# A change to a kernel

A Trainium2 kernel in Tile for eight cores. Each change is traced through the code before it is run; then its result is given, and at the end why.

## The inputs

From the reference program:

~~~python
kernel_name = 'mk_xattn_ffn_d1_seqx_r4_bf0003'
~~~

The reference program's inputs, by name, type and shape, before any split over the cores:

~~~text
x: bfloat16 [32, 112, 256]
ctx_768: bfloat16 [32, 375, 192]
L0_xattn_Wq: bfloat16 [256, 512]
L0_xattn_Wk: bfloat16 [192, 512]
L0_xattn_Wv: bfloat16 [192, 512]
L0_xattn_Wout: bfloat16 [512, 256]
L0_xattn_bout: bfloat16 [256]
L0_ffn_Wr: bfloat16 [256, 8]
L0_ffn_rb: bfloat16 [8]
L0_ffn_W1: bfloat16 [8, 256, 512]
L0_ffn_W2: bfloat16 [8, 512, 256]
L0_ffn_W3: bfloat16 [8, 256, 512]
L0_ffn_Ws1: bfloat16 [256, 512]
L0_ffn_Ws2: bfloat16 [512, 256]
L0_ffn_Ws3: bfloat16 [256, 512]
~~~

## The kernel

This version passes the check below.

~~~python
import concourse.bass as bass
import concourse.tile as tile
from concourse import mybir
from concourse import replica_groups as rg
from concourse import dve_ops
from concourse.masks import make_identity, make_upper_triangular
BF = mybir.dt.bfloat16
F32 = mybir.dt.float32
HF = mybir.dt.float16
ACT = mybir.ActivationFunctionType
ALU = mybir.AluOpType
AX = mybir.AxisListType
NB, T, D, S, C, H, DH = 4, 112, 256, 375, 192, 8, 64
J = 125
TOK = NB * T
E, HID = 8, 512
HT = 2 * T
BIG = 3.0e38
NMIN = 32
ETS = mybir.EngineType
GENG = [ETS.PE, ETS.Activation, ETS.DVE, ETS.Pool]
SHARD = ("core_a", "core_b", "hbm")
def input_shard_spec():
    return {"x": (SHARD, None, None), "ctx_768": (SHARD, None, None)}
def kernel(tc, ins, outs):
    nc = tc.nc
    x_in, ctx_in = ins["x"], ins["ctx_768"]
    out = outs[0]
    with tc.sbuf_pool(name="const", bufs=1) as cp, tc.sbuf_pool(name="work", bufs=3) as wp:
        x = cp.tile([T, NB, D], BF, name="x")
        ctx = cp.tile([J, NB, 3, C], BF, name="ctx")
        wq = cp.tile([128, 2, 512], BF, name="wq")
        wk = cp.tile([128, 512], BF, name="wk")
        wk2 = cp.tile([128, 512], BF, name="wk2")
        wv = cp.tile([128, 512], BF, name="wv")
        wv2 = cp.tile([128, 512], BF, name="wv2")
        wo = cp.tile([128, 4, D], BF, name="wo")
        cr = ctx_in[:, :, :].rearrange("b (p r) c -> p b r c", r=3)
        nc.sync.dma_start(out=ctx[:, 0:1], in_=cr[:, 0:1])
        xr = x_in[:, :, :].rearrange("b t d -> t b d")
        nc.scalar.dma_start(out=x[:, 0:2], in_=xr[:, 0:2])
        nc.sync.dma_start(out=wk[:], in_=ins["L0_xattn_Wk"][0:128, :])
        nc.scalar.dma_start(out=wk2[0:64], in_=ins["L0_xattn_Wk"][128:C, :])
        nc.sync.dma_start(out=wv[:], in_=ins["L0_xattn_Wv"][0:128, :])
        nc.sync.dma_start(out=wv2[0:64], in_=ins["L0_xattn_Wv"][128:C, :])
        nc.scalar.dma_start(out=wq[:], in_=ins["L0_xattn_Wq"][:, :].rearrange("(k p) n -> p k n", p=128))
        nc.sync.dma_start(out=ctx[:, 1:2], in_=cr[:, 1:2])
        nc.scalar.dma_start(out=x[:, 2:4], in_=xr[:, 2:4])
        nc.sync.dma_start(out=ctx[:, 2:4], in_=cr[:, 2:4])
        bout = cp.tile([T, D], BF, name="bout")
        rb = cp.tile([T, E], BF, name="rb")
        wr = cp.tile([128, 2, E], BF, name="wr")
        nc.sync.dma_start(out=bout[:], in_=ins["L0_xattn_bout"][:].unsqueeze(0).to_broadcast([T, D]))
        nc.sync.dma_start(out=rb[:], in_=ins["L0_ffn_rb"][:].unsqueeze(0).to_broadcast([T, E]))
        nc.sync.dma_start(out=wr[:], in_=ins["L0_ffn_Wr"][:, :].rearrange("(k p) n -> p k n", p=128))
        nc.sync.dma_start(out=wo[:], in_=ins["L0_xattn_Wout"][:, :].rearrange("(k p) n -> p k n", p=128))
        ident = cp.tile([128, 128], BF, name="ident")
        w1 = cp.tile([128, 9, 2, HID], BF, name="w1")
        w3 = cp.tile([128, 9, 2, HID], BF, name="w3")
        w2 = cp.tile([128, 9, 4, D], BF, name="w2")
        nc.sync.dma_start(out=w1[:, 8], in_=ins["L0_ffn_Ws1"][:, :].rearrange("(k p) n -> p k n", p=128))
        nc.sync.dma_start(out=w3[:, 8], in_=ins["L0_ffn_Ws3"][:, :].rearrange("(k p) n -> p k n", p=128))
        nc.sync.dma_start(out=w2[:, 8], in_=ins["L0_ffn_Ws2"][:, :].rearrange("(k p) n -> p k n", p=128))
        for e in range(E):
            nc.sync.dma_start(out=w1[:, e], in_=ins["L0_ffn_W1"][e, :, :].rearrange("(k p) n -> p k n", p=128))
            nc.sync.dma_start(out=w3[:, e], in_=ins["L0_ffn_W3"][e, :, :].rearrange("(k p) n -> p k n", p=128))
            nc.sync.dma_start(out=w2[:, e], in_=ins["L0_ffn_W2"][e, :, :].rearrange("(k p) n -> p k n", p=128))
        idh = cp.tile([128, 128], HF, name="idh")
        mhalf = cp.tile([T, NB], F32, name="mhalf")
        qT = cp.tile([128, 4, TOK], HF, name="qT")
        kT = cp.tile([128, 4, NB, S], HF, name="kT")
        v = cp.tile([J, NB, 3, H, DH + 1], HF, name="v")
        ctxT = cp.tile([128, NB, 2, 3, J], BF, name="ctxT")
        xb = cp.tile([T, NB, D], F32, name="xb")
        oT = cp.tile([128, NB, 4, T], HF, name="oT")
        x1 = cp.tile([T, NB, D], F32, name="x1")
        xnT = cp.tile([128, 2, TOK], HF, name="xnT")
        x2T = cp.tile([128, 2, TOK], HF, name="x2T")
        mv = cp.tile([T, 2, NB, 2], F32, name="mv")
        rz = cp.tile([T, NB, 2, 4], F32, name="rz")
        rs = cp.tile([T, 2, NB], F32, name="rs")
        def ln_stats(src, i, b):
            st = wp.tile([T, 6], F32, name="bnst")
            nc.vector.bn_stats(out=st[:], in_=src)
            nc.vector.bn_aggr(out=mv[:, i, b, :], in_=st[:])
        def ln_rstd(i, lo, hi):
            nc.vector.tensor_scalar(out=rs[:, i, lo:hi], in0=mv[:, i, lo:hi, 1], scalar1=1e-5, scalar2=None, op0=ALU.add)
            nc.gpsimd.tensor_tensor(out=rs[:, i, lo:hi], in0=rs[:, i, lo:hi], in1=mhalf[:, 0:hi - lo], op=ALU.pow)
        def ln_apply(dst, src, i, b):
            nc.vector.tensor_scalar(out=dst, in0=src, scalar1=mv[:, i, b, 0:1], scalar2=rs[:, i, b:b + 1], op0=ALU.subtract, op1=ALU.mult)
        xn = cp.tile([T, NB, D], HF, name="xn")
        x2 = cp.tile([128, NB, D], HF, name="x2")
        yT = [cp.tile([128, 2, 704], BF, name=f"yT{i}") for i in range(2)]
        mine = cp.tile([T, NB, D], BF, name="mine")
        every = cp.tile([T, NB, 8, D], BF, name="every")
        orr = out[:, :, :].rearrange("(r b) t d -> t b r d", r=8)
        zz = cp.tile([128, 512], BF, name="zz")
        lt = cp.tile([T, T], BF, name="lt")
        ones = cp.tile([T, 128], BF, name="ones")
        iota1 = cp.tile([128, 256], BF, name="iota1")
        iota8 = cp.tile([T, E], F32, name="iota8")
        slots = cp.tile([T, 2 * HT], HF, name="slots")
        exs = [cp.tile([J, 3, 2, 4, 128], BF, name=f"ex{i}") for i in range(2)]
        class Half:
            pass
        ybuf = [cp.tile([128, 2, 256], BF, name=f"ye{i}") for i in range(5)]
        hs = []
        for i in range(2):
            q = Half()
            q.i, q.b0, q.t0 = i, 2 * i, i * HT
            q.rkm = cp.tile([128, 2, E], F32, name=f"rkm{i}")
            q.ns, q.offv = {}, {}
            q.sp = [nc.tensor.shape_register(i * E + e) for e in range(E)]
            q.sa = [nc.scalar.shape_register(i * E + e) for e in range(E)]
            q.sv = [nc.vector.shape_register(i * E + e) for e in range(E)]
            q.sw = [nc.vector.shape_register(16 + i * E + e) for e in range(E)]
            hs.append(q)
        A, B = hs
        with tc.psum_pool(name="ps", bufs=4) as pp:
            def consts():
                for t in exs:
                    nc.gpsimd.memset(t[:, :, :, :, T:128], 0.0)
                nc.gpsimd.memset(v[:, :, :, :, DH:DH + 1], 1.0)
                nc.gpsimd.tensor_tensor(out=xb[:], in0=x[:], in1=bout[:].unsqueeze(1).to_broadcast([T, NB, D]), op=ALU.add)
                nc.gpsimd.memset(x2[96:128], 0.0)
                nc.gpsimd.memset(ones[:], 1.0)
                make_upper_triangular(nc, lt[:], val=1.0, diag=False)
                nc.gpsimd.iota(iota1[:], pattern=[[1, 256]], base=1, channel_multiplier=0, allow_small_or_imprecise_dtypes=True)
                nc.gpsimd.iota(iota8[:], pattern=[[1, E]], base=0, channel_multiplier=0, allow_small_or_imprecise_dtypes=True)
                nc.gpsimd.iota(slots[:], pattern=[[1, 2 * HT]], base=0, channel_multiplier=0, allow_small_or_imprecise_dtypes=True)
                for q in hs:
                    nc.gpsimd.memset(q.rkm[:], 0.0)
                for t in ybuf:
                    nc.gpsimd.memset(t[:], 0.0)
            def load_ctx(b, eng="v"):
                pt = pp.tile([128, 2, 3, 128], BF, name="mm")
                for r in range(3):
                    nc.tensor.transpose(pt[:, 0, r, 0:J], ctx[:, b, r, 0:128], ident[:J, :J])
                for r in range(3):
                    nc.tensor.transpose(pt[:, 1, r, 0:J], ctxd(b)[:, r], ident[:J, :J])
                evac(eng, ctxT[:, b], pt[:, :, :, 0:J])
            def evac(eng, out, in_):
                (nc.scalar.copy if eng == "a" else nc.vector.tensor_copy)(out=out, in_=in_)
            def ctxd(b):
                return yT[b % 2][0:J, 0, 0:384].rearrange("p (r c) -> p r c", r=3)
            def dup_ctx(b, eng):
                eng.tensor_copy(out=ctxd(b).rearrange("p r (g c) -> p r g c", g=2), in_=ctx[:, b, :, 128:C].unsqueeze(2).to_broadcast([J, 3, 2, 64]))
            def kbanks(b):
                banks[b, 0] = [pp.tile([128, S], F32, name="mm") for _ in range(4)]
            def vbanks(b, tag="mm"):
                if tag == "mm":
                    banks[b, 1] = [pp.tile([J, 512], F32, name="mm") for _ in range(3)]
                else:
                    vtiles[:] = [pp.tile([J, 2, 512], F32, name="s", bufs=2) for _ in range(2)]
                    banks[b, 1] = [t[:, g] for t in vtiles for g in range(2)]
            def k128(b, m, eng=None):
                first = eng is None
                nc.tensor.matmul(banks[b, 0][m][:, 0:S], wk[:, m * 128:(m + 1) * 128], ctxT[:, b, 0].rearrange("p r j -> p (r j)"), start=first, stop=not first)
                if eng:
                    evac(eng, kT[:, m, b, :], banks[b, 0][m][:, 0:S])
            def k64(b, engs=None):
                first = engs is None
                for i in range(2):
                    for g in range(2):
                        m, gs = 2 * i + g, slice(g * 64, (g + 1) * 64)
                        nc.tensor.matmul(banks[b, 0][m][:, 0:S], wk2[gs, m * 128:(m + 1) * 128], ctxT[gs, b, 1].rearrange("p r j -> p (r j)"), start=first, stop=not first)
                    for m in (2 * i, 2 * i + 1):
                        if engs:
                            evac(engs[m], kT[:, m, b, :], banks[b, 0][m][:, 0:S])
            def vpart(b, i):
                return (2, (i - 2) * 256, 256) if b == 0 and i > 1 else (i, 0, 512)
            def vevac(b, i, eng):
                r, c0, n = vpart(b, i)
                evac(eng, v[:, b, r, c0 // DH:(c0 + n) // DH, 0:DH], banks[b, 1][i][:, 0:n].rearrange("p (h d) -> p h d", d=DH))
            def v128(b, i, eng=None):
                r, c0, n = vpart(b, i)
                first = eng is None
                nc.tensor.matmul(banks[b, 1][i][:, 0:n], ctxT[:, b, 0, r, :], wv[:, c0:c0 + n], start=first, stop=not first)
                if eng:
                    vevac(b, i, eng)
            def v64(b, first=True):
                for i in range(len(banks[b, 1])):
                    r, c0, n = vpart(b, i)
                    gs = slice((i % 2) * 64, (i % 2) * 64 + 64)
                    nc.tensor.matmul(banks[b, 1][i][:, 0:n], ctxT[gs, b, 1, r, :], wv2[gs, c0:c0 + n], start=first, stop=not first)
            def qtrans(h):
                pt = pp.tile([128, 2, HT], HF, name="mm")
                for b in range(2):
                    for k in range(2):
                        nc.tensor.transpose(pt[:, k, b * T:(b + 1) * T], xn[:, 2 * h + b, k * 128:(k + 1) * 128], idh[:T, :T])
                nc.vector.tensor_copy(out=xnT[:, :, h * HT:(h + 1) * HT], in_=pt[:])
            def qproj(h, m, eng):
                hs_ = slice(h * HT, (h + 1) * HT)
                pq = pp.tile([128, HT], F32, name="mm")
                for k in range(2):
                    nc.tensor.matmul(pq[:], wq[:, k, m * 128:(m + 1) * 128], xnT[:, k, hs_], start=k == 0, stop=k == 1)
                (nc.scalar.copy if eng == "a" else nc.vector.tensor_copy)(out=qT[:, m, hs_], in_=pq[:])
            def scores(b, r):
                ex = exs[b % 2]
                if 1:
                    s = pp.tile([J, 2, 512], F32, name="s", bufs=2)
                    for m in range(4):
                        for g in range(2):
                            nc.tensor.matmul(s[:, g, m * T:(m + 1) * T], kT[g * 64:(g + 1) * 64, m, b, r * J:(r + 1) * J],
                                             qT[g * 64:(g + 1) * 64, m, b * T:(b + 1) * T], start=True, stop=True)
                    nc.scalar.activation(out=ex[:, r, :, :, 0:T], in_=s[:, :, 0:4 * T].rearrange("p g (m t) -> p g m t", m=4), func=ACT.Exp, scale=0.125)
            def av(b):
                ex = exs[b % 2]
                pos_[b] = []
                for g in range(2):
                    po = pp.tile([128, 4, 128], F32, name="mm")
                    for m in range(4):
                        for r in range(3):
                            nc.tensor.matmul(po[:, m, 0:DH + 1], ex[:, r, g, m, :], v[:, b, r, 2 * m + g, :], start=r == 0, stop=r == 2)
                    pos_[b].append(po)
            def norm(b):
                o = wp.tile([T, 4, 2, DH], HF, name="o", bufs=2)
                for g, po in enumerate(pos_[b]):
                    nc.vector.reciprocal(out=rz[:, b, g], in_=po[0:T, :, DH])
                for g, po in enumerate(pos_[b]):
                    nc.vector.tensor_tensor(out=o[:, :, g], in0=po[0:T, :, 0:DH], in1=rz[:, b, g].unsqueeze(2).to_broadcast([T, 4, DH]), op=ALU.mult)
                os_[b] = o
            def otrans(b, eng="v"):
                pt = pp.tile([128, 4, T], HF, name="mm")
                for m in range(4):
                    nc.tensor.transpose(pt[:, m, :], os_[b][:, m].rearrange("p g d -> p (g d)"), idh[:T, :T])
                (nc.scalar.copy if eng == "a" else nc.vector.tensor_copy)(out=oT[:, b], in_=pt[:])
            os_, pos_, banks, vtiles = {}, {}, {}, []
            def oproj(b):
                px = pp.tile([T, D], F32, name="mm")
                for m in range(4):
                    nc.tensor.matmul(px[:], oT[:, b, m, :], wo[:, m, :], start=m == 0, stop=m == 3)
                nc.vector.tensor_tensor(out=x1[:, b, :], in0=px[:], in1=xb[:, b, :], op=ALU.add)
            def stats2(b, fill=iter(())):
                st = wp.tile([T, 6], F32, name="bnst")
                nc.vector.bn_stats(out=st[:], in_=x1[:, b, :])
                next(fill, None)
                nc.vector.bn_aggr(out=mv[:, 1, b, :], in_=st[:])
                next(fill, None)
                ln_rstd(1, b, b + 1)
                for _ in fill:
                    pass
            def ln2(b):
                ln_apply(x2[0:T, b, :], x1[:, b, :], 1, b)
            def x2t(b, eng="v"):
                pt = pp.tile([128, 2, T], HF, name="mm")
                for k in range(2):
                    nc.tensor.transpose(pt[:, k, :], x2[0:T, b, k * 128:(k + 1) * 128], idh[:T, :T])
                (nc.scalar.copy if eng == "a" else nc.vector.tensor_copy)(out=x2T[:, :, b * T:(b + 1) * T], in_=pt[:])
            def ptile(shape, dt=F32):
                return pp.tile(shape, dt, name="mm")
            def safe1(q):
                z = rz[:, q.b0:q.b0 + 2].rearrange("p b g m -> p (b g m)")
                q.cok = wp.tile([T, 2, 16], BF, name="cok", bufs=1)
                nc.gpsimd.tensor_scalar(out=q.cok[:, 0], in0=z, scalar1=1e-30, scalar2=None, op0=ALU.is_ge)
                nc.gpsimd.tensor_scalar(out=q.cok[:, 1], in0=z, scalar1=1e20, scalar2=None, op0=ALU.is_le)
            def safe2(q):
                pc = ptile([1, 32])
                nc.tensor.matmul(pc[:], ones[:, 0:1], q.cok[:].rearrange("p k z -> p (k z)"), start=True, stop=True)
                q.cnt = wp.tile([1, 1], mybir.dt.int32, name="cnt")
                with nc.allow_low_precision(reason="a count up to 3584"):
                    nc.vector.tensor_reduce(out=q.cnt[:], in_=pc[:], axis=AX.X, op=ALU.add)
            def guard(q):
                _, vals = nc.values_load_multi_w_load_instructions(q.cnt[:], engines=GENG, min_val=0, max_val=32 * T,
                                                                   skip_runtime_bounds_check_because="a sum of 32 x 112 zeros and ones")
                with tc.If(vals[0] < 32 * T, preferred_fallthrough_block=False):
                    for b in (q.b0, q.b0 + 1):
                        exact(b)
                    if q.i:
                        w = wp.tile([1, 1], F32, name="f")
                        nc.scalar.activation(out=w[:], in_=x1[0:1, 0, 0:1], func=ACT.Silu)
            def exact(b):
                p, pn = (mine[:, 2 * i:2 * i + 2, :].rearrange("p b d -> p (b d)")[:, 0:S] for i in range(2))
                pT = yT[1][0:J, 0, 0:3 * T].rearrange("p (r t) -> p r t", r=3)
                of = yT[1][:, 1, 0:4 * T].rearrange("p (m t) -> p m t", m=4)
                for m in range(4):
                    for g in range(2):
                        gs = slice(g * 64, (g + 1) * 64)
                        ps = ptile([T, S])
                        nc.tensor.matmul(ps[:], qT[gs, m, b * T:(b + 1) * T], kT[gs, m, b, :], start=True, stop=True)
                        f = wp.tile([T, 4], F32, name="f")
                        nc.vector.tensor_reduce(out=f[:, 0:1], in_=ps[:], axis=AX.X, op=ALU.max)
                        nc.vector.tensor_scalar(out=f[:, 1:2], in0=f[:, 0:1], scalar1=-0.125, scalar2=None, op0=ALU.mult)
                        nc.scalar.activation(out=p, in_=ps[:], func=ACT.Exp, bias=f[:, 1:2], scale=0.125, accum_out=f[:, 2:3])
                        nc.vector.reciprocal(out=f[:, 3:4], in_=f[:, 2:3])
                        nc.vector.tensor_scalar(out=pn, in0=p, scalar1=f[:, 3:4], scalar2=None, op0=ALU.mult)
                        pt = ptile([J, 3, T], BF)
                        for r in range(3):
                            nc.tensor.transpose(pt[:, r], pn[:, r * J:(r + 1) * J], ident[:T, :T])
                        nc.scalar.copy(out=pT, in_=pt[:])
                        po = ptile([64, T])
                        for r in range(3):
                            nc.tensor.matmul(po[:], v[:, b, r, 2 * m + g, 0:DH], pT[:, r], start=r == 0, stop=r == 2)
                        nc.scalar.copy(out=of[gs, m], in_=po[:])
                px = ptile([T, D])
                for m in range(4):
                    nc.tensor.matmul(px[:], of[:, m], wo[:, m, :], start=m == 0, stop=m == 3)
                nc.vector.tensor_tensor(out=x1[:, b, :], in0=px[:], in1=xb[:, b, :], op=ALU.add)
                stats2(b)
                ln2(b)
                x2t(b)
            def route1(q):
                q.pl = ptile([T, 2, E])
                for b in range(2):
                    for k in range(2):
                        nc.tensor.matmul(q.pl[:, b, :], x2T[:, k, q.t0 + b * T:q.t0 + (b + 1) * T], wr[:, k, :], start=k == 0, stop=k == 1)
                sel = wp.tile([T, 2, E], F32, name="sel")
                lg = wp.tile([T, 2, E], F32, name="lg", bufs=1)
                yield
                nc.vector.scalar_tensor_tensor(out=sel[:], in0=q.pl[:], scalar=0.0625, in1=rb[:].unsqueeze(1).to_broadcast([T, 2, E]), op0=ALU.mult, op1=ALU.add)
                yield
                nc.scalar.copy(out=lg[:], in_=q.pl[:])
                mx = wp.tile([T, 2, 8], F32, name="mx")
                ix = wp.tile([T, 2, 8], mybir.dt.uint32, name="ix")
                yield
                for b in range(2):
                    nc.vector.max(out=mx[:, b], in_=sel[:, b])
                yield
                for b in range(2):
                    nc.vector.max_index(out=ix[:, b], in_max=mx[:, b], in_values=sel[:, b])
                yield
                idx = wp.tile([T, 2, 2], F32, name="idx")
                nc.vector.tensor_copy(out=idx[:].rearrange("p k b -> p b k"), in_=ix[:, :, 0:2])
                yield
                G = wp.tile([T, 2, 4, E], BF, name="G")
                q.G = G
                i8 = iota8[:].unsqueeze(1).to_broadcast([T, 4, E])
                ib = idx[:].rearrange("p k b -> p (k b)").unsqueeze(2).to_broadcast([T, 4, E])
                nc.vector.tensor_tensor(out=G[:, 0], in0=i8, in1=ib, op=ALU.is_equal)
                nc.vector.tensor_tensor(out=G[:, 1], in0=i8, in1=ib, op=ALU.is_gt)
                yield
                q.M = wp.tile([T, 2, 2, E], BF, name="M")
                nc.vector.tensor_tensor(out=q.M[:], in0=G[:, :, 0:2], in1=G[:, :, 2:4], op=ALU.add)
                df = wp.tile([T, 2, E], F32, name="df")
                t2 = wp.tile([T, 2, E], F32, name="t2")
                dl = q.dl = wp.tile([T, 2], F32, name="dl")
                nc.vector.tensor_tensor(out=df[:], in0=G[:, 0, 0:2], in1=G[:, 0, 2:4], op=ALU.subtract)
                yield
                nc.vector.tensor_tensor(out=t2[:], in0=df[:], in1=lg[:], op=ALU.mult)
                yield
                nc.vector.tensor_reduce(out=dl[:], in_=t2[:], axis=AX.X, op=ALU.add)
            def route2(q):
                M = q.M
                rk = ptile([128, 4, 2 * E])
                q.rk = rk
                cn = rk[:, 2, :].rearrange("p (s e) -> p s e", s=2)
                for b in range(2):
                    nc.tensor.matmul(cn, ones[:], M[:, :, b, :], start=b == 0, stop=b == 1)
                nc.tensor.matmul(rk[0:T, 0, 0:E], lt[:], M[:, 0, 0, :], start=True, stop=True)
                nc.tensor.matmul(rk[0:T, 0, E:2 * E], lt[:], M[:, 0, 1, :], start=True, stop=False)
                nc.tensor.matmul(rk[0:T, 0, E:2 * E], ones[:, 0:T], M[:, 0, 0, :], start=False, stop=True)
                yield
                ci = wp.tile([1, 2, E], mybir.dt.int32, name="ci")
                nc.vector.tensor_scalar(out=ci[:, 0], in0=rk[0:1, 2, 0:E], scalar1=float(NMIN), scalar2=None, op0=ALU.max)
                nc.vector.tensor_copy(out=ci[:, 1], in_=rk[0:1, 2, E:2 * E])
                q.ci = ci
                yield
                nc.vector.scalar_tensor_tensor(out=q.rkm[0:T], in0=rk[0:T, 0, :].rearrange("p (b e) -> p b e", b=2), scalar=1.0, in1=M[:, 0], op0=ALU.add, op1=ALU.mult)
                q.pos = wp.tile([T, 2, E], F32, name="pos")
                offc = wp.tile([T, E], F32, name="offc")
                nc.vector.tensor_copy(out=offc[:], in_=rk[0:T, 2, E:2 * E])
                yield
                nc.vector.tensor_tensor(out=q.pos[:], in0=rk[0:T, 0, :].rearrange("p (b e) -> p b e", b=2), in1=offc[:].unsqueeze(1).to_broadcast([T, 2, E]), op=ALU.add)
            def route3(q):
                th = wp.tile([T, 2], F32, name="th")
                nc.scalar.activation(out=th[:], in_=q.dl[:], func=ACT.Tanh, scale=0.03125)
                q.w = wp.tile([T, 2, 2], F32, name="w")
                for k, sg in ((0, 1.0), (1, -1.0)):
                    nc.gpsimd.tensor_scalar(out=q.w[:, k], in0=th[:], scalar1=sg, scalar2=1.0, op0=ALU.mult, op1=ALU.add)
            def late_regs(q):
                _, v4 = nc.values_load_multi_w_load_instructions(q.ci[:, 1, 4:8], engines=[ETS.DVE], min_val=0, max_val=2 * HT,
                                                                 skip_runtime_bounds_check_because="a prefix sum of counts of 448 slots")
                q.offv = {4 + i: v4[i] for i in range(1, 4)}
            def regs(q, engs):
                why = "a count of tokens, at least NMIN, or a prefix sum of counts of 448 slots"
                for e in engs:
                    if e == ETS.Pool:
                        _, q.off = nc.values_load_multi_w_load_instructions(q.ci[:, 1], engines=[e], min_val=0, max_val=2 * HT, skip_runtime_bounds_check_because=why)
                    else:
                        _, q.ns[e] = nc.values_load_multi_w_load_instructions(q.ci[:, 0], engines=[e], min_val=NMIN, max_val=HT, skip_runtime_bounds_check_because=why)
            def shapes(q, h, engs):
                r = slice(h, h + 4)
                for e in engs:
                    ns = q.ns[e][r]
                    if e == ETS.PE:
                        nc.tensor.move_shape(q.sp[r], [[(1, n)] for n in ns])
                    elif e == ETS.DVE:
                        nc.vector.move_shape(q.sv[r], [[(1, n)] for n in ns])
                        nc.vector.move_shape(q.sw[r], [[(1, n), (256, 2)] for n in ns])
                    else:
                        nc.scalar.move_shape(q.sa[r], [[(1, n), (256, 2)] for n in ns])
            def places(q):
                pk = wp.tile([T, 2, 2, E], F32, name="pk")
                nc.vector.tensor_tensor(out=pk[:], in0=q.G[:, 0].rearrange("p (k b) e -> p k b e", k=2),
                                        in1=q.pos[:].unsqueeze(1).to_broadcast([T, 2, 2, E]), op=ALU.mult)
                pkr = wp.tile([T, 2, 2], F32, name="pkr")
                nc.vector.tensor_reduce(out=pkr[:].rearrange("p k b -> p (k b)"), in_=pk[:].rearrange("p k b e -> p (k b) e"), axis=AX.X, op=ALU.add)
                yield
                oh = wp.tile([T, 2, 2, 2 * HT], HF, name="oh", bufs=2)
                q.PT = wp.tile([T, 4, HT], HF, name="PT", bufs=2)
                for b in range(2):
                    for k in range(2):
                        nc.vector.tensor_scalar(out=oh[:, b, k], in0=slots[:], scalar1=pkr[:, k, b:b + 1], scalar2=q.w[:, k, b:b + 1], op0=ALU.is_equal, op1=ALU.mult)
                        yield
                for h in range(2):
                    pr = ptile([T, 2, HT])
                    for c in range(2):
                        for b in range(2):
                            for k in range(2):
                                nc.tensor.matmul(pr[:, c, b * T:(b + 1) * T], oh[:, b, k, (2 * h + c) * T:(2 * h + c + 1) * T], idh[0:T, 0:T], start=k == 0, stop=k == 1)
                    (nc.vector.tensor_copy if q.i else nc.scalar.copy)(out=q.PT[:, 2 * h:2 * h + 2], in_=pr[:, :, :])
                    yield
            def shared_up(q, pr, defer=False, pool=False):
                if pr == 0:
                    q.hTs = wp.tile([128, 4, 256], BF, name="hTs", bufs=2)
                hT = q.hTs
                if 1:
                    pt = pp.tile([128, 2, 2, 256], F32, name="s", bufs=2)
                    for i, w in ((0, w3), (1, w1)):
                        for j in range(2):
                            m = pr * 2 + j
                            for k in range(2):
                                nc.tensor.matmul(pt[:, i, j, 0:HT], w[:, 8, k, m * 128:(m + 1) * 128], x2T[:, k, q.t0:q.t0 + HT], start=k == 0, stop=k == 1)
                    sl = wp.tile([128, 2, 256], BF, name="sl")
                    nc.scalar.activation(out=sl[:, :, 0:HT], in_=pt[:, 0, :, 0:HT], func=ACT.Silu)
                    if pool:
                        up_ = yT[q.i][:].bitcast(F32)
                        nc.scalar.copy(out=up_[:, :, 0:HT], in_=pt[:, 1, :, 0:HT])
                        nc.gpsimd.tensor_tensor(out=hT[:, pr * 2:pr * 2 + 2, 0:HT], in0=up_[:, :, 0:HT], in1=sl[:, :, 0:HT], op=ALU.mult)
                        return
                    mul = lambda: nc.vector.tensor_tensor(out=hT[:, pr * 2:pr * 2 + 2, 0:HT], in0=pt[:, 1, :, 0:HT], in1=sl[:, :, 0:HT], op=ALU.mult)
                    return mul if defer else mul()
            def shared_down(q, b):
                hT = q.hTs
                if 1:
                    py = ptile([T, D])
                    for m in range(4):
                        nc.tensor.matmul(py[:], hT[:, m, b * T:(b + 1) * T], w2[:, 8, m, :], start=m == 0, stop=m == 3)
                    nc.vector.tensor_tensor(out=x1[:, q.b0 + b, :], in0=py[:], in1=x1[:, q.b0 + b, :], op=ALU.add)
            st = {}
            def pick(q, e):
                sv = q.sv[e]
                P = wp.tile([128, 2, 256], BF, name="P", bufs=4)
                st[q.i, e] = P
                for b in range(2):
                    nc.vector.tensor_scalar(out=P[:, b, 0:HT].shape_from_register(sv), in0=iota1[:, 0:HT].shape_from_register(sv),
                                            scalar1=q.rkm[:, b, e:e + 1], scalar2=None, op0=ALU.is_equal)
            def gather(q, e):
                sp, sa = q.sp[e], q.sa[e]
                P = st[q.i, e]
                g = ptile([128, 2, 256])
                for c in range(2):
                    for b in range(2):
                        nc.tensor.matmul(g[:, c, 0:HT].shape_from_register(sp), x2[:, q.b0 + b, c * 128:(c + 1) * 128], P[:, b, 0:HT].shape_from_register(sp),
                                         start=b == 0, stop=b == 1)
                xg = wp.tile([128, 2, 256], BF, name="xg", bufs=5)
                nc.scalar.activation(out=xg[:, :, 0:HT].shape_from_register(sa), in_=g[:, :, 0:HT].shape_from_register(sa), func=ACT.Copy)
                st[q.i, e] = [xg, None]
            def up(q, e, pr):
                sp, sa, sw = q.sp[e], q.sa[e], q.sw[e]
                xg = st[q.i, e][0]
                if pr == 0:
                    st[q.i, e][1] = wp.tile([128, 4, 256], BF, name="hT", bufs=4)
                hT = st[q.i, e][1]
                pt = pp.tile([128, 2, 2, 256], F32, name="s", bufs=2)
                for i, w in ((0, w3), (1, w1)):
                    for j in range(2):
                        m = pr * 2 + j
                        for k in range(2):
                            nc.tensor.matmul(pt[:, i, j, 0:HT].shape_from_register(sp), w[:, e, k, m * 128:(m + 1) * 128],
                                             xg[:, k, 0:HT].shape_from_register(sp), start=k == 0, stop=k == 1)
                sl = wp.tile([128, 2, 256], BF, name="sl")
                nc.scalar.activation(out=sl[:, :, 0:HT].shape_from_register(sa), in_=pt[:, 0, :, 0:HT].shape_from_register(sa), func=ACT.Silu)
                nc.vector.custom_op(dve_ops.TENSOR_MUL_SAT, out=hT[:, pr * 2:pr * 2 + 2, 0:HT].shape_from_register(sw), in0=pt[:, 1, :, 0:HT].shape_from_register(sw),
                                    in1=sl[:, :, 0:HT].shape_from_register(sw), s0=BIG, s1=-BIG)
            def down(q, e):
                sp, sv = q.sp[e], q.sv[e]
                xg, hT = st.pop((q.i, e))
                y = ptile([128, 2, 256])
                for c in range(2):
                    for m in range(4):
                        nc.tensor.matmul(y[:, c, 0:HT].shape_from_register(sp), w2[:, e, m, c * 128:(c + 1) * 128], hT[:, m, 0:HT].shape_from_register(sp),
                                         start=m == 0, stop=m == 3)
                ye = ybuf[(q.i * E + e) % len(ybuf)]
                if q.i and e < 5:
                    nc.vector.tensor_copy(out=ye[:, :, 0:HT].shape_from_register(q.sw[e]), in_=y[:, :, 0:HT].shape_from_register(q.sw[e]))
                else:
                    nc.scalar.activation(out=ye[:, :, 0:HT].shape_from_register(q.sa[e]), in_=y[:, :, 0:HT].shape_from_register(q.sa[e]), func=ACT.Copy)
                if e in q.offv:
                    nc.vector.tensor_copy(out=yT[q.i][:, :, bass.ds(q.offv[e], HT)], in_=ye[:, :, 0:HT])
                else:
                    nc.gpsimd.tensor_copy(out=yT[q.i][:, :, bass.ds(q.off[e], HT)], in_=ye[:, :, 0:HT])
            def combine(q, cc):
                ys = wp.tile([T, 4, D], BF, name="ys", bufs=1)
                for h in range(2):
                    pt = None if q.i else ptile([T, 2, D], BF)
                    for c in range(2 * h, 2 * h + 2):
                        if q.i:
                            pt = pp.tile([T, 1, D], BF, name="s", bufs=2) if h else ptile([T, 1, D], BF)
                        for k in range(2):
                            nc.tensor.transpose(pt[:, 0 if q.i else c % 2, k * 128:(k + 1) * 128], yT[q.i][:, k, c * T:(c + 1) * T], ident[:])
                        if q.i:
                            (nc.vector.tensor_copy if c % 2 else nc.scalar.copy)(out=ys[:, c], in_=pt[:, 0])
                    if not q.i:
                        (nc.vector.tensor_copy if h else nc.scalar.copy)(out=ys[:, 2 * h:2 * h + 2], in_=pt[:])
                    yield
                for b in range(2):
                    py = ptile([T, D])
                    for c in range(4):
                        nc.tensor.matmul(py[:], q.PT[:, c, b * T:(b + 1) * T], ys[:, c, :], start=c == 0, stop=c == 3)
                    bb = q.b0 + b
                    nc.vector.scalar_tensor_tensor(out=mine[:, bb], in0=py[:], scalar=0.5, in1=x1[:, bb, :], op0=ALU.mult, op1=ALU.add)
                    yield
            def send(cc, bs, queues):
                n = 4
                for arm in tc.SwitchCoreId([ETS.Pool] + list(dict.fromkeys(e for e, _ in queues))):
                    rank = arm.logical % 8
                    pas = [rg.PhysicalAddress.from_phys(rg.logical_to_physical_core_id(arm.logical - rank + r, arm.node_id_4), node_id=arm.node_id_4) for r in range(8)]
                    masks = [rg.get_dma_mask_from_physical(p.phys, pas[0].phys) for p in pas]
                    for b in bs:
                        cc.remote_dma(every[:, b, rank], mine[:, b], remote_sem=cc.sems[2 * b + rank // n], pid=pas[0].pnc, routing_id=pas[0].rid, dma_engine_mask=masks[rank])
                    if rank == 0:
                        for g, (_, queue) in enumerate(queues):
                            for b in bs:
                                rs_ = slice(n * g, n * g + n)
                                cc.wait_inc(cc.sems[2 * b + g], sum(bin(m).count("1") for m in masks[rs_]), acquire=[every[:, b, rs_]])
                                queue.dma_start(out=orr[:, b, rs_], in_=every[:, b, rs_])
            def warm(n, cols=512, tag="mm"):
                pd = pp.tile([128, 512] if tag == "mm" else [128, 1024], F32, name=tag, bufs=4 if tag == "mm" else 2)
                for _ in range(n):
                    nc.tensor.matmul(pd[:, 0:cols], zz[:, 0:128], zz[:, 0:cols], start=True, stop=True)
            def attention():
                make_identity(nc, ident[:])
                nc.gpsimd.memset(mhalf[:], -0.5)
                nc.vector.memset(zz[:], 0.0)
                nc.vector.tensor_copy(out=idh[:], in_=ident[:])
                warm(5)
                dup_ctx(0, nc.vector)
                load_ctx(0)
                for w in (wk2, wv2):
                    nc.scalar.copy(out=w[64:128], in_=w[0:64])
                warm(2)
                for b in range(2):
                    ln_stats(x[:, b, :], 0, b)
                ln_rstd(0, 0, 2)
                dup_ctx(1, nc.gpsimd)
                kbanks(0)
                vbanks(0, "s")
                for m in range(4):
                    k128(0, m)
                for i in range(4):
                    v128(0, i)
                for b in range(2):
                    ln_apply(xn[:, b, :], x[:, b, :], 0, b)
                k64(0, "aaav")
                v64(0, False)
                qtrans(0)
                t0, t1 = vtiles
                evac("a", v[:, 0, 2, :, 0:DH].rearrange("p (g h) d -> p g h d", g=2), t1[:, :, 0:256].rearrange("p g (h d) -> p g h d", d=DH))
                evac("v", v[:, 0, 0:2, :, 0:DH], t0[:].rearrange("p r (h d) -> p r h d", d=DH))
                for b in range(2, NB):
                    ln_stats(x[:, b, :], 0, b)
                ln_rstd(0, 2, NB)
                load_ctx(1)
                for b in range(2, NB):
                    dup_ctx(b, nc.gpsimd)
                consts()
                for m in range(4):
                    qproj(0, m, "a")
                scores(0, 0)
                scores(0, 1)
                for b in range(2, NB):
                    ln_apply(xn[:, b, :], x[:, b, :], 0, b)
                ra = route1(A)
                def ra1(k):
                    for _ in range(k):
                        next(ra, None)
                kbanks(1)
                for m in range(4):
                    k128(1, m)
                scores(0, 2)
                k64(1, "vava")
                for b in range(3):
                    n = b + 1
                    if b:
                        for m in range(4):
                            k128(n, m, "va"[m % 2])
                            if m == 0:
                                ln2(b - 1)
                        x2t(b - 1, "a")
                    else:
                        load_ctx(2)
                        qtrans(1)
                        for m in range(4):
                            qproj(1, m, "va"[m % 2])
                    if b == 2:
                        guard(A)
                    av(b)
                    norm(b)
                    if b == 2:
                        ra1(2)
                    if b == 1:
                        load_ctx(b + 2)
                    scores(n, 0)
                    scores(n, 1)
                    vbanks(n)
                    v64(n)
                    otrans(b)
                    if b == 2:
                        ra1(1)
                        v128(n, 0, "a")
                        v128(n, 1, "a")
                        ra1(5)
                        v128(n, 2, "v")
                    else:
                        v128(n, 0, "v")
                        v128(n, 1, "a")
                        v128(n, 2, "a")
                    if b == 1:
                        safe1(A)
                    oproj(b)
                    if b == 2:
                        scores(n, 2)
                        rank = route2(A)
                        next(rank)
                        stats2(b, rank)
                        regs(A, [ETS.DVE, ETS.Pool])
                        shapes(A, 0, [ETS.DVE])
                        A.rest = ra
                    else:
                        stats2(b)
                        if b:
                            safe2(A)
                        scores(n, 2)
                        kbanks(n + 1)
                        k64(n + 1)
            def ffn(cc):
                rb_ = route1(B)
                def rb1(k):
                    for _ in range(k):
                        next(rb_, None)
                tw = wp.tile([1, 1], F32, name="f")
                nc.scalar.activation(out=tw[:], in_=x1[0:1, 0, 0:1], func=ACT.Silu)
                regs(A, [ETS.Activation])
                shapes(A, 0, [ETS.Activation])
                mul0 = shared_up(A, 0, True)
                av(3)
                norm(3)
                shared_up(A, 1, pool=True)
                regs(A, [ETS.PE])
                shapes(A, 0, [ETS.PE])
                pick(A, 0)
                ln2(2)
                otrans(3)
                gather(A, 0)
                x2t(2, "a")
                safe1(B)
                pick(A, 1)
                mul0()
                oproj(3)
                gather(A, 1)
                stats2(3, A.rest)
                pick(A, 2)
                shapes(A, 4, [ETS.DVE, ETS.Activation, ETS.PE])
                items = [(A, 0), (A, 1), (A, 2), (B, -1)] + [(A, e) for e in range(3, E)] + [(B, e) for e in range(E)]
                n = len(items)
                pa, pb, ca, cb = places(A), places(B), combine(A, cc), combine(B, cc)
                def go_up(i, pr):
                    if i < n:
                        q, e = items[i]
                        shared_up(q, pr, pool=pr == 1) if e < 0 else up(q, e, pr)
                def go_pick(i):
                    if i < n and items[i][1] >= 0:
                        pick(*items[i])
                def go_gather(i):
                    if i < n and items[i][1] >= 0:
                        gather(*items[i])
                def go_down(i):
                    if i >= 0:
                        q, e = items[i]
                        if e < 0:
                            shared_down(q, 0)
                        else:
                            down(q, e)
                def nx(g, k=1):
                    return lambda: [next(g, None) for _ in range(k)]
                AL = [ETS.DVE, ETS.Activation, ETS.PE]
                mid = {2: [nx(rb_, 2)]}
                pre = {0: [lambda: shared_down(A, 0), lambda: ln2(3), lambda: safe2(B)], 1: [lambda: x2t(3, "v"), lambda: route3(A)], 2: [nx(rb_, 5)], 3: [nx(rb_, 9)],
                       4: [lambda: [None for _ in route2(B)]], 5: [nx(pa)], 6: [nx(pa)], 7: [nx(pa)], 8: [nx(pa), lambda: shapes(B, 4, AL)], 9: [nx(pa), nx(pb)],
                       10: [nx(pa), nx(pb)], 11: [nx(pa), nx(pb)], 12: [nx(pb)], 13: [nx(pb)], 15: [nx(pb)], 16: [nx(pb)]}
                post = {0: [lambda: shared_down(A, 1)], 1: [lambda: guard(B)],
                        4: [lambda: regs(B, AL + [ETS.Pool]), lambda: route3(B)], 5: [lambda: shapes(B, 0, AL)], 6: [lambda: shared_down(B, 1)],
                        11: [nx(ca)], 12: [nx(ca)], 13: [nx(ca)], 14: [nx(ca, 2), lambda: send(cc, (0, 1), [(ETS.SP, nc.sync)] * 2), lambda: late_regs(B)]}
                def run(table, i):
                    for f in table.get(i, ()):
                        f()
                for i in range(n + 2):
                    go_up(i, 0)
                    go_pick(i + 3)
                    run(mid, i)
                    go_up(i, 1)
                    if i:
                        go_gather(i + 2)
                    run(pre, i)
                    if not i:
                        go_gather(i + 2)
                    go_down(i - 2)
                    run(post, i)
                warm(2)
                for _ in cb:
                    pass
            with tc.collective(replica_groups=[list(range(8))], shared_outs=[every[:]], sems=2 * NB) as cc:
                with tc.manual_schedule(engines={ETS.PE, ETS.Activation, ETS.DVE, ETS.Pool}):
                    attention()
                    ffn(cc)
                send(cc, (2, 3), [(ETS.SP, nc.sync), (ETS.Activation, nc.scalar)])
~~~

## The check

Each version is built for the chip and then run in the instruction-level simulator with its race detector on. The run must end, and the outputs must be finite and agree with the reference within bounds. A version can fail by a data race, a semaphore race, a deadlock, NaN or inf, wrong values, a read of memory that it has not written, or a refusal by the build. The simulator fills memory that was never written with NaN and refuses most reads of bytes that still belong to an earlier tile. Tile gives a tile its slot at its first write; tiles of one tag take their slots in the order in which the code first writes them, while other ready work may be reordered; a deadlock over slots is found when the kernel is built. The race detector takes semaphore waits and drains, with what follows from them, as order. Queue order serves between TensorE's matmuls and transposes, except in the row-tile case below; on another engine it does not order a compute instruction's write after an earlier compute instruction's read, whatever the distance. It also counts as data races, when nothing orders them, two engines on one PSUM bank and 32-partition quadrant, reads included; two matmuls from different row tiles of one tiling mode into one bank and quadrant; and two Pool instructions in which different Q7 cores both read or both write the same 16 partitions, the cores being counted from each operand's start partition. A wait on an engine's compute instruction covers its earlier compute instructions. Most reads of SBUF or PSUM bytes last written under another tensor's name are refused, padding included.

## Change 1, to the kernel above

~~~diff
--- before.py
+++ after.py
@@ -183,8 +183,8 @@
                     r, c0, n = vpart(b, i)
                     gs = slice((i % 2) * 64, (i % 2) * 64 + 64)
                     nc.tensor.matmul(banks[b, 1][i][:, 0:n], ctxT[gs, b, 1, r, :], wv2[gs, c0:c0 + n], start=first, stop=not first)
-            def qtrans(h):
-                pt = pp.tile([128, 2, HT], HF, name="mm")
+            def qtrans(h, tag="mm"):
+                pt = pp.tile([128, 2, HT], HF, name=tag, bufs=4 if tag == "mm" else 2)
                 for b in range(2):
                     for k in range(2):
                         nc.tensor.transpose(pt[:, k, b * T:(b + 1) * T], xn[:, 2 * h + b, k * 128:(k + 1) * 128], idh[:T, :T])
@@ -558,10 +558,10 @@
                 t0, t1 = vtiles
                 evac("a", v[:, 0, 2, :, 0:DH].rearrange("p (g h) d -> p g h d", g=2), t1[:, :, 0:256].rearrange("p g (h d) -> p g h d", d=DH))
                 evac("v", v[:, 0, 0:2, :, 0:DH], t0[:].rearrange("p r (h d) -> p r h d", d=DH))
+                load_ctx(1)
                 for b in range(2, NB):
                     ln_stats(x[:, b, :], 0, b)
                 ln_rstd(0, 2, NB)
-                load_ctx(1)
                 for b in range(2, NB):
                     dup_ctx(b, nc.gpsimd)
                 consts()
@@ -579,26 +579,26 @@
                 for m in range(4):
                     k128(1, m)
                 scores(0, 2)
-                k64(1, "vava")
+                k64(1, "vvva")
+                qtrans(1, "s")
+                load_ctx(2)
+                for m in range(4):
+                    qproj(1, m, "va"[m % 2])
                 for b in range(3):
                     n = b + 1
                     if b:
                         for m in range(4):
                             k128(n, m, "va"[m % 2])
-                            if m == 0:
-                                ln2(b - 1)
-                        x2t(b - 1, "a")
-                    else:
-                        load_ctx(2)
-                        qtrans(1)
-                        for m in range(4):
-                            qproj(1, m, "va"[m % 2])
+                        ln2(b - 1)
+                    av(b)
                     if b == 2:
+                        x2t(1, "a")
                         guard(A)
-                    av(b)
                     norm(b)
+                    if b == 1:
+                        x2t(0, "a")
                     if b == 2:
-                        ra1(2)
+                        ra1(3)
                     if b == 1:
                         load_ctx(b + 2)
                     scores(n, 0)
@@ -607,7 +607,6 @@
                     v64(n)
                     otrans(b)
                     if b == 2:
-                        ra1(1)
                         v128(n, 0, "a")
                         v128(n, 1, "a")
                         ra1(5)
@@ -628,9 +627,9 @@
                         shapes(A, 0, [ETS.DVE])
                         A.rest = ra
                     else:
-                        stats2(b)
                         if b:
                             safe2(A)
+                        stats2(b)
                         scores(n, 2)
                         kbanks(n + 1)
                         k64(n + 1)
~~~

### Trace

**Step 1. Hunks.**
- `qtrans` gains a tag. With "s" its [128, 2, 224] HF tile takes an "s" slot (bufs 2) instead of an "mm" slot (bufs 4).
- `load_ctx(1)` moves ahead of `ln_stats` and `ln_rstd` for batches 2 and 3. It touches ctxT[:,1], yT[1] and one mm slot.
- `k64(1, "vvva")` moves one evacuation from ACT to DVE.
- `qtrans(1, "s")`, `load_ctx(2)` and `qproj(1, m)` leave trip b=0 and stand before the loop, with `qtrans` now first.
- `ln2(b-1)` follows all four `k128`. `x2t(0)` follows `norm(1)`. `x2t(1)` follows `av(2)`, so `guard(A)` now stands between `av(2)` and `norm(2)`.
- `ra1(2)` plus a later `ra1(1)` become `ra1(3)`.
- At b=1, `safe2(A)` precedes `stats2(1)`.

**Step 2. Is the "s" tile in `qtrans` legal and fully written?** It holds 2 x 224 x 2 = 896 bytes per partition, inside one 2 KiB bank of the slot. Four transposes write k = 0, 1 and columns 0:112 and 112:224, over 128 output partitions, so `in_=pt[:]` reads only written bytes. The Trainium skill says a 2-byte PE transpose writes pairs as 4-byte words; runs of 112 are even and start at byte 0 or 224 of a row of 448, so every pair is aligned. The evacuation is one DVE instruction. `xn[:, 2]` and `xn[:, 3]` are written by the `ln_apply` loop before `ra = route1(A)`.

**Step 3. Which "s" slot does it wait for?** After `vtiles` are evacuated, `scores(0,0)` and `scores(0,1)` take the two slots. `scores(0,2)` reuses the first one freed and `qtrans` the next. Each is freed by an ACT Exp that stands earlier in the code and needs only earlier PE work. `scores(1,0)` then waits for the Exp of (0,2) or the DVE copy out of `qtrans`, both already issued. No cycle arises here.

**Step 4. `load_ctx(1)` earlier.** It reads `ctxd(1)` in yT[1], written by `dup_ctx(1, nc.gpsimd)` before `kbanks(0)`. `dup_ctx(3)`, which overwrites those bytes, is still later in the code, so Tile records the write after the read. Its mm slot comes from the four `kbanks(0)` tiles, evacuated by `k64(0, "aaav")`, or from `qtrans(0)`. DVE gets the ctxT copy before `bn_stats`, and neither depends on the other.

**Step 5. mm slots from `kbanks(1)` to the loop.** `k128(1, m)` fills all four slots. `k64(1, "vvva")` then indexes engs[0..3] = v, v, v, a. PE writes m=0 and 1, then 2 and 3, all before `load_ctx(2)` asks for a slot. `load_ctx(2)` takes whichever slot is freed by the DVE copies; the four `qproj` tiles follow as ACT and DVE release. On DVE the order is three k copies, the xnT copy, the ctxT copy, then `qproj` m=0 and m=2. Each needs PE work earlier than the next in the same order. ctxd(2) in yT[0] was written by `dup_ctx(2)`, before `consts()`.

**Step 6. Trip b=0.** `av(0)` takes two slots and `norm(0)` frees them. `v64(1)` takes three, so the third may wait for `norm(0)`, which stands before it on DVE. `otrans` and `oproj` follow as before. `k64(2)` reads ctxT[:,2], now evacuated before the loop.

**Step 7. Trip b=1.** DVE runs the k copies for m=0 and 2, `ln2(0)`, `norm(1)`, then the ctxT copy for batch 3. PE runs four `k128`, `av(1)`, `x2t(0)`, `load_ctx(3)`. `x2t(0)` needs `ln2(0)`, which waits for no later PE work. Its ACT copy stands before the Exp of `scores(2,0)` and needs the transposes, which PE issues after `av(1)`; `av(1)` needs Exps already behind it on ACT. At most two po and one pt are live, so a fourth slot remains for `load_ctx(3)`.

**Step 8. `safe2(A)` before `stats2(1)`.** The matmul into `pc` needs `q.cok`, written by Pool in `safe1(A)` before `oproj(1)`. That Pool work needs only rz for batches 0 and 1. The DVE reduce waits for `pc` ahead of `bn_stats`; PE reaches `pc` straight after `oproj(1)`, whose x1 add is earlier on DVE. `q.cnt` is still written before `guard(A)`.

**Step 9. Can slots run out in `guard(A)`?** `av(2)` now leaves two po tiles live across the `tc.If`, since `norm(2)` comes after it. An If block cannot be interleaved with outside work, so inside `exact` only two mm slots serve. The other two are free: `kbanks(3)` was emptied by the `k128(3, m)` copies, and the `x2t(1)` tile is freed by its ACT copy issued before the If. Inside, `ps` is last read by the Exp, `pt` by `nc.scalar.copy(out=pT, ...)`, `po` by the copy into `of`, `px` by the x1 add. Each reader needs no later tile, so two slots suffice, even one. Were slots handed out by strict rotation, the second inner tile would need a po slot and stick. Allocation is from a free pool, so a held slot is skipped.

**Step 10. Does the taken branch damage the held po or later data?** `exact` writes mine, yT[1], x1, x2 and x2T for batches 0 and 1, and mv and rs. It does not write exs, rz or po. yT[1] last served ctxd(3), read by `load_ctx(3)` in trip 1. `x2t(1)` stands before the guard, so `exact` still overwrites x2T after it, and route1 reads x2T only after the If.

**Step 11. `ra1(3)`.** The first `next` issues the `pl` matmuls, the second `sel` on DVE, the third `lg` on ACT. x2T for batches 0 and 1 is complete. The total stays 3 + 5 = 8 steps. `pl` is now released by `sel` and `lg` before the Exp of `scores(3,0)`, earlier than before; `v64(3)` takes three slots and `otrans(2)` the fourth, with po freed by `norm(2)` and `pl` by `lg`. The DVE and ACT reads of `pl` share a bank, which Tile's bank tracker serializes.

**Step 12. `ln2` later.** It reads mv and rs of batch b-1, from `stats2(b-1)` in the previous trip, and writes x2[0:112] after the Pool memset of rows 96:128. Both orders are tracked.

**Step 13. Forecast.** No moved read precedes its writer, and no engine order closes a cycle. The riskiest new access is the pair of po tiles held over the `tc.If`; it is closed by the readers inside `exact` (`nc.scalar.copy(out=pT, in_=pt[:])` and its fellows), which let two free slots circulate. A residual deadlock risk remains in how slots are handed out within the If. The expectation is a pass.

Verdict before the run: it passes the check (chance of passing: 80 in 100).

### Result

The version deadlocked.

~~~text
concourse.bass_interp.DeadlockException: Deadlock detected!
Tile mm_673 (needed by I-672, BassTileConditionalBlock from kernel.py::266) is waiting for a slot of tag 'mm' (without tag= or offset=, a tile's tag is its name) of pool 'ps' (bufs=4); only 2 of that tag's slots are held (by mm_636, mm_649), but this control-flow block can't start until as many are free as its body uses.
If the tiles on a line above must be live at the same time, raise bufs= for their tag or give some of them another tag.
Core 0, ins I-994, InstReciprocal from kernel.py::219 deadlocked waiting for instruction I-672, BassTileConditionalBlock from kernel.py::266 to start in instruction I-994
Core 0, ins I-995, InstReciprocal from kernel.py::219 deadlocked waiting for instruction I-994, InstReciprocal from kernel.py::219 to start in instruction I-995
Core 0, ins I-996, InstTensorTensor from kernel.py::221 deadlocked waiting for instruction I-994, InstReciprocal from kernel.py::219 to complete in instruction I-996
Core 0, ins I-996, InstTensorTensor from kernel.py::221 deadlocked waiting for instruction I-995, InstReciprocal from kernel.py::219 to start in instruction I-996
Core 0, ins I-997, InstTensorTensor from kernel.py::221 deadlocked waiting for instruction I-996, InstTensorTensor from kernel.py::221 to start in instruction I-997
Core 0, ins I-999, InstMatmult from kernel.py::306 deadlocked waiting for instruction I-832, InstTensorCopy from kernel.py::249 to complete in instruction I-999
Core 0, ins I-999, InstMatmult from kernel.py::306 deadlocked waiting for instruction I-672, BassTileConditionalBlock from kernel.py::266 to start in instruction I-999
Core 0, ins I-999, InstMatmult from kernel.py::306 deadlocked waiting for instruction I-990, InstMatmult from kernel.py::248 to start in instruction I-999
Core 0, ins I-1000, InstMatmult from kernel.py::306 deadlocked waiting for
~~~

## Trying a fix

The message says the `tc.If` block I-672 needs mm_673 while mm_636 and mm_649 hold two of the four 'mm' slots. Those two are likely the `po` tiles that `av(2)` writes. The change moved `av(b)` ahead of `guard(A)` but left `norm(b)` behind it. The block waits for those slots, their readers in `norm(2)`, I-994 to I-996, stand after the block, and I-994 waits for I-672 to start: a cycle. Step 9 let two free slots circulate inside `exact`, but the block starts only when as many are free as its body uses, and `exact` uses more than two. One repair is to read both `po` tiles before the block. Placing `guard(A)` after `norm(2)` does so and keeps `av(2)` ahead of `x2t(1)`. `guard(B)` already follows `norm(3)`.

~~~diff
--- before.py
+++ after.py
@@ -594,9 +594,9 @@
                     if b == 2:
                         x2t(1, "a")
-                        guard(A)
                     norm(b)
                     if b == 1:
                         x2t(0, "a")
                     if b == 2:
+                        guard(A)
                         ra1(3)
                     if b == 1:
~~~

Before the block, `norm(2)` reads both `po` tiles, the ACT copy in `x2t(1)` empties its tile, and `k128(3, m)` has emptied `kbanks(3)`, so all four slots can be free. `exact` touches neither `rz` nor `o`, and `route1` still reads x2T after the guard. Afterwards `pl`, three `vbanks(3)` tiles and the `otrans(2)` tile need five slots, but `sel` and `lg` free `pl` first. The remaining risk is a race that the deadlock hid. Chance of passing: 88 in 100.

The patched version passed the check.

The pass confirms that `guard(A)` after `norm(2)` ends the deadlock, and nothing the first fault hid failed; the patched version was not run on a chip. The patch cures the fault and gives up only the block's place between `av(2)` and `norm(2)`. The paragraph before the patch ends the readers of the `po` tiles at I-996, but I-997, "InstTensorTensor from kernel.py::221", is the second multiply in `norm` and reads one too.

## Why change 1 failed

The deciding rule comes from the message: a control-flow block "can't start until as many are free as its body uses". Slots held across the block by tiles its body does not use therefore count against it, however quickly the tiles inside would release theirs. In the passing kernel `guard(A)` precedes `av(b)`, so no `mm` tile whose reader comes later is held.

On a chip. The build stops while the instructions are being ordered, so no program exists and nothing reaches a chip.

The trace in hindsight. Step 9 went wrong. It asked the right question, found the two `po` tiles live across the `tc.If`, and concluded that "two slots suffice, even one". It assumed that tiles inside the block take and release slots one by one, as in straight code. Nothing was quoted for that; "Allocation is from a free pool" does not say that a block may start with fewer slots than its body uses.

The step had itself noted that an If block "cannot be interleaved with outside work". Had it asked what the block needs before it starts, the printed lines gave the warning. Each call of `exact` makes 8×3 tiles `ps`, `pt`, `po`, plus `px` and the one in `x2t`: 26 a call, 52 `mm` tiles in the body, against `bufs=4` and two held. These are tiles, not slots: the versions that pass have the same body with `bufs=4`, so it uses at most four slots, and the refusal with two free shows that it uses more than two. The exact start rule is stated only in the message, and the count Tile derived is not printed.

Step 13 repeated the error by naming the readers inside `exact` as what closes the risk, though it did leave a residual deadlock risk over slots within the If. Its "no engine order closes a cycle" was false too.

To carry over. When a change leaves a control-flow block between a pool tile's first write and its last use, whichever of them it moved, add the slots held across the block by tiles its body does not use to those its body uses under that tag. The body's tiles may share slots, so it never uses more than `bufs`, but a body that makes many tiles may use them all. Compare the sum with `bufs`, because Tile does not start the block until as many slots as the body uses are free of tiles that the body does not use.
